# A change to a kernel

A Trainium2 kernel in raw Bass. Each change is traced through the code before it is run; then its result is given, and at the end why.

## The inputs

From the reference program:

~~~python
kernel_name = 'mk_seq_preln_d2_jaxref_r8_32ae03'
~~~

The reference program's inputs, by name, type and shape:

~~~text
L0_attn_x: float32 [8, 256, 256]
L0_attn_W: float32 [256, 256]
L0_attn_g1: float32 [16]
L0_attn_g2: float32 [16]
L0_attn_g3: float32 [16]
L0_ffn_gate_w: float32 [4, 256]
L0_ffn_w1: float32 [4, 512, 256]
L0_ffn_w3: float32 [4, 512, 256]
L0_ffn_w2: float32 [4, 256, 512]
L0_ffn_sw1: float32 [256, 256]
L0_ffn_sw3: float32 [256, 256]
L0_ffn_sw2: float32 [256, 256]
L1_attn_Wk: float32 [256, 256]
L1_attn_Wv: float32 [256, 256]
L1_attn_Wr: float32 [256, 256]
L1_attn_Wo: float32 [256, 256]
L1_attn_tm_k: float32 [1, 1, 256]
L1_attn_tm_v: float32 [1, 1, 256]
L1_attn_tm_r: float32 [1, 1, 256]
L1_attn_time_decay: float32 [256]
L1_attn_time_first: float32 [256]
L1_attn_ln_g: float32 [256]
L1_attn_ln_b: float32 [256]
L1_ffn_gate_w: float32 [8, 256]
L1_ffn_gate_b: float32 [8]
L1_ffn_w1: float32 [8, 512, 256]
L1_ffn_b1: float32 [8, 512]
L1_ffn_w2: float32 [8, 256, 256]
L1_ffn_b2: float32 [8, 256]
~~~

## The kernel

This version passes the check below. Parts that the changes do not touch are left out, as marked.

~~~python
from contextlib import ExitStack, contextmanager
import numpy as np
import concourse.bass as bass
from concourse import mybir
ALU = mybir.AluOpType
ACT = mybir.ActivationFunctionType
F32 = mybir.dt.float32
F32R = mybir.dt.float32r
AX_X = mybir.AxisListType.X
P = 128
B, T, D = 8, 256, 256
TOK = B * T
NT = TOK // P
KB = D // P
S = T // P
NH, DH = 16, 16
NP = NH // 2
LN_EPS = 1e-5
# ... lines 19 to 21 left out
def at_least(eng, semaphore, value):
    if not (isinstance(value, int) and value <= 0):
        eng.wait_ge(semaphore, value)
# ... lines 25 to 29 left out
        last = pe.matmul(out, lhs(a, k), rhs(c, k), start=(n == 0), stop=(n == len(steps) - 1))
    return last
def aggregate(dve, m, aggr_done):
    for t in range(NT):
        last = dve.bn_aggr(m.mv[:, t, :], m.bn6[:, t, :])
    last.then_inc(aggr_done, 1)
    dve.wait_ge(aggr_done, 1)
class Names:
    pass
def shared_memory(nc, ctx):
    m = Names()
    sb = lambda name, shape, dt=F32: ctx.enter_context(nc.sbuf_tensor(name, shape, dt))
    m.x_res = sb("x_res", [P, NT, D])
    m.ident = sb("ident", [P, P])
    m.bn6 = sb("bn6", [P, NT, 6])
    m.mv = sb("mv", [P, NT, 2])
    m.var_eps = sb("var_eps", [P, NT])
    m.rstd = sb("rstd", [P, NT])
    m.neg_half = sb("neg_half", [P, 512])
# ... lines 49 to 51 left out
    m.count_up = sb("count_up", [P, P])
    m.group_starts = sb("group_starts", [P, NT])
    m.token = sb("token", [P, 2 * NT])
    m.neg_row = sb("neg_row", [P, 1])
    m.expert_less = {tag: sb(f"expert_less_{tag}", [P, e]) for tag, e in (("f0", 4), ("f1", 8))}
    m.banks = ctx.enter_context(nc.psum_tensor("banks", [P, 8, 512], F32))
    return m
def setup_phase(nc, m, A, ctx):
    I32 = mybir.dt.int32
    ints = {n: ctx.enter_context(nc.sbuf_tensor(f"int_{n}", [P, w], I32)) for n, w in
            (("count_up", P), ("group_starts", NT), ("token", 2 * NT), ("neg_row", 1), ("f0", 4), ("f1", 8))}
    iota_done = nc.alloc_semaphore("iota_done")
    upper_ready = nc.alloc_semaphore("upper_ready")
    x_here, id_zero, id_ready, half_ready, bn_done, aggr_done, eps_done, rstd_done = (
        nc.alloc_semaphore(n) for n in
        ("x_here", "id_zero", "id_ready", "half_ready", "bn_done", "aggr_done", "eps_done", "rstd_done"))
    block = ctx.enter_context(nc.Block())
    @block.sync
    def _(sp):
        x_tiles = A["L0_attn_x"].rearrange("(t p) d -> p t d", p=P)
        for half in range(2):
            sp.dma_start(m.x_res[:, half * NT // 2:(half + 1) * NT // 2, :],
                         x_tiles[:, half * NT // 2:(half + 1) * NT // 2, :]).then_inc(x_here, 16)
    @block.gpsimd
    def _(pool):
        pool.memset(m.ident[:], 0.0).then_inc(id_zero, 1)
        pool.memset(m.neg_half[:], -0.5).then_inc(half_ready, 1)
        pool.wait_ge(id_zero, 1)
        pool.affine_select(out=m.ident[:], in_=m.ident[:], compare_op=ALU.not_equal, fill=1.0, base=0,
                           pattern=[[-1, P]], channel_multiplier=1).then_inc(id_ready, 1)
        pool.memset(m.ones[:], 1.0).then_inc(upper_ready, 1)
        pool.wait_ge(upper_ready, 1)
        pool.affine_select(out=m.upper[:], in_=m.ones[:], compare_op=ALU.is_ge, fill=0.0, base=-1,
# ... lines 85 to 91 stand in the diff
        pool.wait_ge(half_ready, 1)
        pool.wait_ge(eps_done, 1)
        pool.tensor_tensor(m.rstd[:], m.var_eps[:], m.neg_half[:, 0:NT], ALU.pow).then_inc(rstd_done, 1)
    @block.vector
    def _(dve):
        dve.wait_ge(iota_done, 6)
        dve.wait_ge(upper_ready, 1)
        for name, to in (("count_up", m.count_up), ("group_starts", m.group_starts), ("token", m.token),
                         ("neg_row", m.neg_row), ("f0", m.expert_less["f0"]), ("f1", m.expert_less["f1"])):
            dve.tensor_copy(to[:], ints[name][:])
        dve.tensor_copy(m.ones_r[:], m.ones[:])
        dve.wait_ge(x_here, 32)
        for t in range(NT):
            last = dve.bn_stats(m.bn6[:, t, :], m.x_res[:, t, :])
        last.then_inc(bn_done, 1)
        dve.wait_ge(bn_done, 1)
        aggregate(dve, m, aggr_done)
        dve.tensor_scalar(m.var_eps[:], m.mv[:, :, 1], LN_EPS, None, ALU.add).then_inc(eps_done, 1)
def attention_phase(nc, m, A, ctx):
    SMALL_BOUND = 60.0
    sb = lambda name, shape, dt=F32: ctx.enter_context(nc.sbuf_tensor(name, shape, dt))
    sem = lambda name: nc.alloc_semaphore(name)
# ... lines 114 to 136 left out
    (loaded, gaps_zero, whi_done, w_split, gq_step, gq_ready, xn_ready, xt_in_psum, xth, xtl, w_ready, sq_done,
# ... lines 138 to 140 left out
     max_found, max_ready, turned_in_psum, turned_ready) = (
        sem("a_" + n) for n in
# ... lines 143 to 219 left out
        for step in (w.split_y, w.project, w.add):
# ... lines 221 to 228 left out
    class Work:
# ... lines 230 to 243 left out
        def rows(self, b, g, z): pass
# ... lines 245 to 248 left out
    block = ctx.enter_context(nc.Block())
    @block.sync
    def _(sp):
        sp.dma_start(wt_stage[:], A["L0_attn_WT"].rearrange("(k p) n -> p k n", p=P)).then_inc(loaded, 16)
        sp.dma_start(w_stage[:], A["L0_attn_W"].rearrange("(k p) n -> p k n", p=P)).then_inc(loaded, 16)
        for g, name in ((g1, "L0_attn_g1"), (g2, "L0_attn_g2"), (g3, "L0_attn_g3")):
            sp.dma_start(g[:], A[name].rearrange("(o d) -> o d", o=1).broadcast_to([P, DH])).then_inc(loaded, 16)
    @block.tensor
    def _(pe):
        class PE(Work):
# ... lines 259 to 276 left out
            def ahead(self, b, p, z):
# ... lines 278 to 282 left out
                for j, st in enumerate((qst, kst)):
                    for s in range(S):
                        rows = st[:, z, s * NH + 2 * p:s * NH + 2 * p + 2, :, :]
# ... lines 286 to 321 left out
            def rows(self, b, g, z):
                pe.wait_ge(outt_ready, 4 * b + g + 1)
                for s in range(S):
                    last = pe.transpose(yraw(g)[:, s * P:(s + 1) * P], outt[:, g % 2, s * P:(s + 1) * P], m.ident[:])
                last.then_inc(yraw_in_psum, 1)
# ... lines 327 to 347 left out
    def _(act):
# ... lines 349 to 404 left out
    def _(dve):
        class Dve(Work):
# ... lines 407 to 423 left out
            def head_norm(self, b, z):
# ... lines 425 to 427 left out
                wide = lambda g: g[:].unsqueeze(1).broadcast_to([P, S * NH, DH])
                dve.tensor_tensor(u[:], tr.rearrange("p (h d) -> p h d", d=DH),
                                  rr[:].unsqueeze(2).broadcast_to([P, S * NH, DH]), ALU.mult).then_inc(u_ready, 1)
                dve.wait_ge(u_ready, b + 1)
                dve.tensor_tensor(q[:], u[:], wide(gq), ALU.mult).then_inc(q_done, 1)
                at_least(dve, av_done, NP * (b - 1))
                dve.tensor_tensor(vv[:, z, :, 0, :], u[:], wide(g3), ALU.mult).then_inc(v_ready, 1)
            def stack_low(self, b, z):
                at_least(dve, qk_in_psum, NP * (b - 1))
                dve.wait_ge(kh_done, b + 1)
                dve.tensor_tensor(kst[:, z, :, 1, :], u[:], f32(kst[:, z, :, 0, :]), ALU.subtract).then_inc(kst_ready, 1)
                dve.wait_ge(qh_done, b + 1)
                dve.tensor_tensor(qst[:, z, :, 2, :], q[:], f32(qst[:, z, :, 0, :]), ALU.subtract).then_inc(qst_ready, 1)
# ... lines 441 to 449 left out
            def now(self, b, p, z):
# ... lines 451 to 461 left out
                dve.tensor_tensor(v2[:, :, :, 1, :], v1[:, :, :, 0, :],
                                  r2.unsqueeze(3).broadcast_to([P, S, 2, DH]), ALU.mult).then_inc(vr_ready, 1)
            def rows(self, b, g, z):
                dve.wait_ge(yraw_in_psum, 4 * b + g + 1)
                at_least(dve, ytok_done, 4 * b + g)
                raw = yraw(g).rearrange("p (s h r d) -> p s h r d", s=S, h=4, r=2)
                r4 = rs[:, z, 4 * g * S:4 * (g + 1) * S].rearrange("p (h s) -> p s h", s=S)
                dve.tensor_tensor(ytmp[:], raw[:, :, :, 0, :], r4.unsqueeze(3).broadcast_to([P, S, 4, DH]),
                                  ALU.mult).then_inc(ytmp_done, 1)
                dve.wait_ge(ytmp_done, 4 * b + g + 1)
                dve.tensor_tensor(ytok[:, z, :, 4 * g * DH:4 * (g + 1) * DH].rearrange("p s (h d) -> p s h d", d=DH),
                                  raw[:, :, :, 1, :], ytmp[:], ALU.add).then_inc(ytok_done, 1)
            def split_y(self, b):
                dve.wait_ge(yth, b + 1)
                dve.tensor_tensor(yt_lo[:], tr, f32(yt_hi[:]), ALU.subtract).then_inc(ytl, 1)
            def add(self, b):
                dve.wait_ge(proj_done, b + 1)
                two = m.x_res[:, bass.ds(S * b, S), :]
                dve.tensor_tensor(two, two, tr.rearrange("p (s c) -> p s c", s=S), ALU.add).then_inc(x1_done, 1)
# ... lines 481 to 485 left out
                last.then_inc(bn_done, 1)
        steps = [0]
        def then(ins):
            steps[0] += 1
            ins.then_inc(gq_step, 1)
            dve.wait_ge(gq_step, steps[0])
# ... lines 492 to 501 left out
        dve.tensor_tensor(w_lo[:], w_stage[:], f32(w_hi[:]), ALU.subtract).then_inc(w_split, 1)
        dve.wait_ge(gaps_zero, 1)
        either(dve, Dve)
        dve.wait_ge(bn_done, B)
        aggregate(dve, m, aggr_done)
        dve.tensor_scalar(m.var_eps[:], m.mv[:, :, 1], LN_EPS, None, ALU.add).then_inc(eps_done, 1)
    @block.gpsimd
    def _(pool):
        class Pool(Work):
            def squares(self, b):
                pool.wait_ge(mse_done, b + 1)
                at_least(pool, u_ready, b)
                pool.tensor_tensor(rr[:], ms_eps[:], m.neg_half[:, 0:S * NH], ALU.pow).then_inc(rr_ready, 1)
        pool.memset(vv[:, :, :, 1, :], 0.0)
        pool.memset(vs[:], 0.0)
        pool.memset(f32(qst[:, :, :, 3, :]), 0.0)
        pool.memset(f32(kst[:, :, :, 3, :]), 0.0).then_inc(gaps_zero, 1)
        schedule(pool, Pool(False))
        pool.wait_ge(eps_done, 1)
        pool.tensor_tensor(m.rstd[:], m.var_eps[:], m.neg_half[:, 0:NT], ALU.pow).then_inc(rstd_done, 1)
class Mixture:
    def __init__(self, tag, experts, hidden, gated, shared, slope, lin_bias):
        self.tag, self.experts, self.hidden, self.shared = tag, experts, hidden, shared
        self.gated = gated
        self.slope = slope
# ... lines 527 to 532 stand in the diff
    k.w13 = [[sb(f"w13_{part}{kb}", [P, v.experts, 2 * v.hidden], F32R) for kb in range(KB)] for part in ("hi", "lo")]
# ... lines 534 to 547 stand in the diff
    HSB = HS // P
    sb = lambda name, shape, dt=F32: ctx.enter_context(nc.sbuf_tensor(f"{v.tag}r_{name}", shape, dt))
    sem = lambda name: nc.alloc_semaphore(f"{v.tag}r_{name}")
    xn = sb("xn", [P, 2, S, D])
    xt_hi, xt_lo = sb("xt_hi", [P, 2, KB, S * P], F32R), sb("xt_lo", [P, 2, KB, S * P], F32R)
# ... lines 553 to 555 left out
    w_shapes = ((KB, 2 * v.hidden), (v.hb, D))
# ... lines 557 to 564 left out
    if v.lin_bias:
        bias_stage1, bias_stage2 = sb("bias1", [2, E, 2 * v.hidden]), sb("bias2", [2, E, D])
    (small_here, shared_here, xn_ready, stored0, stored1, xt_in_psum, xth, xtl, lg_in_psum, lg_done, up_done,
     th_done, s1_done, h_done, hh_done, hl_done, down_done, added, hi_done, lo_done, gate_done, bias_done) = (
        sem(n) for n in
        "small_here shared_here xn_ready stored0 stored1 xt_in_psum xth xtl lg_in_psum lg_done up_done "
        "th_done s1_done h_done hh_done hl_done down_done added hi_done lo_done gate_done bias_done".split())
    stage_here, w_hi_done, w_lo_done = ({key: sem(f"{n}{key[0]}{key[1]}") for key in stages}
                                        for n in ("stage_here", "w_hi_done", "w_lo_done"))
# ... lines 574 to 580 stand in the diff
    C = B
    def schedule(eng, w):
        def slot(c, z, half):
            at = c if isinstance(c, int) else 1
            if v.shared and at > 0:
# ... lines 586 to 614 left out
    block = ctx.enter_context(nc.Block())
    small = 16 * (1 + 3 * bool(v.lin_bias))
    @block.sync
    def _(sp):
        sp.dma_start(gate_stage[:], A["gateT"].rearrange("(k p) n -> p k n", p=P)).then_inc(small_here, 16)
        if v.lin_bias:
            sp.dma_start(gate_b[:], A["gate_b"].rearrange("(o d) -> o d", o=1).broadcast_to([P, E])).then_inc(small_here, 16)
            sp.dma_start(bias_stage1[:], A["b1"].rearrange("(o e) n -> o e n", o=1).broadcast_to([2, E, 2 * v.hidden])).then_inc(small_here, 16)
            sp.dma_start(bias_stage2[:], A["b2"].rearrange("(o e) n -> o e n", o=1).broadcast_to([2, E, D])).then_inc(small_here, 16)
        if v.shared:
            sp.dma_start(s13_stage[:], A["s13T"].rearrange("(k p) n -> p k n", p=P)).then_inc(shared_here, 16)
            sp.dma_start(s2_stage[:], A["s2T"].rearrange("(k p) n -> p k n", p=P)).then_inc(shared_here, 16)
# ... lines 627 to 633 stand in the diff
                    return
                for kind in w_kinds[z]:
                    if not first:
                        sp.wait_ge(w_lo_done[kind, z], half + 1)
                    sp.dma_start(stages[kind, z][:].unsqueeze(1), w_dram[kind][:, expert_at(c + 2, half + 1), :, :]).then_inc(stage_here[kind, z], 16)
        Sp().weights(-2, 0, -1, first=True)
        Sp().weights(-1, 1, -1, first=True)
# ... lines 641 to 649 stand in the diff
    def _(pe):
        class PE(Work):
            def turn(self, c, z):
                pe.wait_ge(xn_ready, c + 1)
                at_least(pe, xth, c)
                at_least(pe, xtl, c)
                for kb in range(KB):
                    for s in range(S):
                        last = pe.transpose(m.banks[:, 0, (kb * S + s) * P:(kb * S + s + 1) * P],
# ... lines 659 to 695 left out
    def _(act):
        class Act(Work):
            def turn(self, c, z):
                act.wait_ge(xt_in_psum, c + 1)
                at_least(act, up_done, c - 1)
                act.activation(xt_hi[:, z].rearrange("p k t -> p (k t)"), m.banks[:, 0, :], ACT.Copy).then_inc(xth, 1)
            def products(self, c, z):
                if v.shared:
                    act.wait_ge(up_done, c + 1)
                    at_least(act, s1_done, c - 1)
                    act.activation(th[:, z], m.banks[:, 2 + 2 * z, :], ACT.Tanh, scale=v.slope / 2).then_inc(th_done, 1)
            def second_h(self, c, z):
                act.wait_ge(h_done, c + 1)
                at_least(act, down_done, c)
                act.activation(h_hi[:, z].rearrange("p k t -> p (k t)"), h[:, z], ACT.Copy).then_inc(hh_done, 1)
# ... lines 711 to 717 left out
        if v.shared:
            act.wait_ge(shared_here, 32)
            act.activation(s13_hi[:], s13_stage[:], ACT.Copy)
            act.activation(s2_hi[:], s2_stage[:], ACT.Copy).then_inc(hi_done, 1)
        schedule(act, Act())
    @block.vector
    def _(dve):
        class Dve(Work):
            def norm(self, c, z, half):
                at_least(dve, xt_in_psum, c - 1)
                if not (isinstance(c, int) and c < 2):
                    dve.wait_ge(stored[z], 16 * half)
# ... lines 730 to 734 left out
            def turn(self, c, z):
                dve.wait_ge(xth, c + 1)
                at_least(dve, up_done, c - 1)
                dve.tensor_tensor(xt_lo[:, z].rearrange("p k t -> p (k t)"), m.banks[:, 0, :],
                                  f32(xt_hi[:, z]).rearrange("p k t -> p (k t)"), ALU.subtract).then_inc(xtl, 1)
            def products(self, c, z):
# ... lines 741 to 743 left out
                if v.lin_bias:
                    ins = dve.tensor_tensor(out, lg, gate_b[:].unsqueeze(2).broadcast_to([P, E, S]), ALU.add)
                else:
                    ins = dve.tensor_copy(out, lg)
                ins.then_inc(lg_done, 1)
# ... lines 749 to 757 left out
            def second_h(self, c, z):
                dve.wait_ge(hh_done, c + 1)
                at_least(dve, down_done, c)
                dve.tensor_tensor(h_lo[:, z].rearrange("p k t -> p (k t)"), h[:, z],
                                  f32(h_hi[:, z]).rearrange("p k t -> p (k t)"), ALU.subtract).then_inc(hl_done, 1)
            def down(self, c, z):
                dve.wait_ge(down_done, c + 1)
                two = m.x_res[:, bass.ds(S * c, S), :]
                dve.tensor_tensor(two, two, m.banks[:, 6 + z, :].rearrange("p (s c) -> p s c", s=S), ALU.add).then_inc(added, 1)
# ... lines 767 to 776 left out
        dve.tensor_tensor(gate_lo[:], gate_stage[:], f32(gate_hi[:]), ALU.subtract).then_inc(gate_done, 1)
        if v.lin_bias:
            flat = lambda t: t[0:2].rearrange("p e n -> p (e n)")
            dve.wait_ge(bias_zero, 1)
# ... lines 781 to 788 left out
        if v.shared:
            dve.wait_ge(hi_done, 1)
            dve.tensor_tensor(s13_lo[:], s13_stage[:], f32(s13_hi[:]), ALU.subtract)
            dve.tensor_tensor(s2_lo[:], s2_stage[:], f32(s2_hi[:]), ALU.subtract).then_inc(lo_done, 1)
        schedule(dve, Dve())
def rank_phase(nc, m, v, k, ctx):
    E, NTL = v.experts, v.tiles
    I32, F16 = mybir.dt.int32, mybir.dt.float16
    sb = lambda name, shape, dt=F32: ctx.enter_context(nc.sbuf_tensor(f"{v.tag}k_{name}", shape, dt))
    sem = lambda name: nc.alloc_semaphore(f"{v.tag}k_{name}")
# ... lines 799 to 802 left out
    total = sb("total", [P, NT])
    count, before, zeros = sb("count", [P, E, NT]), sb("before", [P, E, NT]), sb("zeros", [P, E * NT])
    upto_here = sb("upto_here", [P, E, NT])
    ne, full, group_end, base = sb("ne", [P, E]), sb("full", [P, E, NT]), sb("group_end", [P, E]), sb("base", [P, E])
    groups_of = sb("groups_of", [P, E])
# ... lines 808 to 818 stand in the diff
    block = ctx.enter_context(nc.Block())
    @block.gpsimd
    def _(pool):
        pool.memset(zeros[:], 0.0).then_inc(zeros_ready, 1)
    @block.scalar
    def _(act):
# ... lines 825 to 830 stand in the diff
        flat = both[:].rearrange("p e t -> p (e t)")
        pe.matmul(m.banks[:, 0, 0:E * NT], m.upper[:], flat, start=True, stop=True)
# ... lines 833 to 841 stand in the diff
        def then(ins):
            done[0] += 1
            ins.then_inc(step, 1)
            dve.wait_ge(step, done[0])
        source = lg
        for c in range(2):
            then(dve.tensor_reduce(mx[:, c, :], e_last(source[:]), AX_X, ALU.max))
            then(dve.tensor_tensor(eq[:], source[:], over_e(mx[:, c, :]), ALU.is_equal))
# ... lines 850 to 858 left out
        dve.tensor_tensor(diff[:], mx[:, 1, :], mx[:, 0, :], ALU.subtract).then_inc(ranked, 1)
        dve.wait_ge(ranked, 1)
        dve.tensor_tensor(eq[:], lg[:], over_e(mx[:, 0, :]), ALU.subtract).then_inc(picks, 1)
# ... lines 862 to 868 left out
        dve.wait_ge(listed, 1)
        dve.wait_ge(zeros_ready, 1)
# ... lines 871 to 874 left out
        then(dve.tensor_tensor(ne[:], upto_here[:, :, NT - 1], before[:, :, 0], ALU.subtract))
# ... lines 876 to 878 left out
        then(dve.tensor_tensor(base[:], group_end[:], groups_of[:], ALU.subtract))
        then(dve.scalar_tensor_tensor(out=base[:], in0=base[:], scalar=float(P), in1=before[:, :, 0],
                                      op0=ALU.mult, op1=ALU.subtract))
        then(dve.tensor_tensor(flat(rank), m.banks[:, 0, 0:E * NT], flat(before), ALU.add))
        then(dve.tensor_tensor(rank[:], rank[:], over_t(base[:]), ALU.add))
# ... lines 884 to 922 stand in the diff
    lin = lambda t: up_banks(t)[:, HID:2 * HID]
    x_turned = lambda t: m.banks[:, 4 + t % 2, 0:D]
    h_turned = m.banks[:, 6, 0:HID]
    y_psum = m.banks[:, 7, 0:D]
    def schedule(w):
# ... lines 928 to 930 left out
        for t in range(NTL):
            if t + 2 < NTL:
                w.turn_x(t + 2)
            if t + 1 < NTL:
                w.up(t + 1)
            w.turn_h(t)
            if t > 0:
                w.down(t - 1)
        w.down(NTL - 1)
# ... lines 940 to 956 stand in the diff
            expert = {}
            def turn_x(self, t):
                pe.wait_ge(gathered[t % GB], 16 * (t // GB + 1))
                at_least(pe, xtl, t - 1)
                for kb in range(KB):
                    last = pe.transpose(x_turned(t)[:, kb * P:(kb + 1) * P], xg[:, t % GB, kb * P:(kb + 1) * P], m.ident[:])
# ... lines 963 to 1000 left out
    def _(act):
        class Act:
            def turn_x(self, t):
                act.wait_ge(xt_in_psum, t + 1)
                at_least(act, up_done, t - 1)
                act.activation(xt_hi[:, t % 2, :], x_turned(t), ACT.Copy).then_inc(xth, 1)
            def up(self, t):
                act.wait_ge(up_done, t + 1)
                at_least(act, s1_done, t - 1)
                act.activation(th[:, t % 2, :], glu(t), ACT.Tanh, scale=v.slope / 2).then_inc(th_done, 1)
            def turn_h(self, t):
                act.wait_ge(ht_in_psum, t + 1)
                at_least(act, down_done, t - 1)
# ... lines 1014 to 1022 stand in the diff
    def _(dve):
        class Dve:
            def turn_x(self, t):
                dve.wait_ge(xth, t + 1)
                at_least(dve, up_done, t - 1)
                dve.tensor_tensor(xt_lo[:, t % 2, :], x_turned(t), f32(xt_hi[:, t % 2, :]), ALU.subtract).then_inc(xtl, 1)
            def up(self, t):
                dve.wait_ge(th_done, t + 1)
                at_least(dve, h_done, t - 1)
                dve.scalar_tensor_tensor(out=s1[:, t % 2, :], in0=th[:, t % 2, :], scalar=1.0, in1=glu(t), op0=ALU.add,
                                         op1=ALU.mult).then_inc(s1_done, 1)
                dve.wait_ge(s1_done, t + 1)
                at_least(dve, ht_in_psum, t - 1)
                dve.scalar_tensor_tensor(out=h[:, t % 2, :], in0=lin(t), scalar=float(v.lin_bias), in1=s1[:, t % 2, :],
                                         op0=ALU.add, op1=ALU.mult).then_inc(h_done, 1)
            def turn_h(self, t):
                dve.wait_ge(hth, t + 1)
                at_least(dve, down_done, t - 1)
                dve.scalar_tensor_tensor(out=ht_lo[:, t % 2, :], in0=h_turned, scalar=0.5, in1=f32(ht_hi[:, t % 2, :]),
# ... lines 1042 to 1055 stand in the diff
        for t in range(NT):
            at_least(pool, both_added, t - GB + 1)
            for c in range(2):
# ... lines 1059 to 1067 stand in the diff
            z, x_t = t % GB, m.x_res[:, t, :]
            for c in range(2):
                dve.wait_ge(gathered[z][c], 16 * (t // GB + 1))
                ins = dve.scalar_tensor_tensor(out=x_t, in0=y[:, z, c, :], scalar=k.weight[:, c, t:t + 1], in1=x_t,
                                               op0=ALU.mult, op1=ALU.add)
                if c == 0:
                    ins.then_inc(one_added, 1)
# ... lines 1075 to 1094 stand in the diff
    sem = lambda name: nc.alloc_semaphore("r_" + name)
    w_stage, w_mixed = sb("w_stage", [P, 4, KB, D]), sb("w_mixed", [P, 3, 2, KB, D])
    w_hi, w_lo = sb("w_hi", [P, 3, 2, KB, D], F32R), sb("w_lo", [P, 3, 2, KB, D], F32R)
    wo_hi, wo_lo = sb("wo_hi", [P, KB, D], F32R), sb("wo_lo", [P, KB, D], F32R)
    tm, tm_less = sb("tm", [P, 3, KB]), sb("tm_less", [P, 3, KB])
# ... lines 1100 to 1108 left out
        sb(n, [P, EB, T]) for n in ("dif", "f2v", "e2v", "e1a", "num", "den", "rden", "wkv", "c", "sq", "lnv", "rw"))
    ve, rstd = sb("ve", [P, S]), sb("rstd", [P, S])
# ... lines 1111 to 1115 left out
    done = {n: sem(n) for n in names.split()}
# ... lines 1117 to 1184 left out
    block = ctx.enter_context(nc.Block())
    @block.sync
    def _(sp):
        for i, n in enumerate("kvro"):
            sp.dma_start(w_stage[:, i], A[f"W{n}T"].rearrange("(k p) n -> p k n", p=P)).then_inc(done["loaded"], 16)
        for i, n in enumerate("kvr"):
            sp.dma_start(tm[:, i, :], A[f"tm_{n}"].rearrange("(k p) -> p k", p=P),
                         allow_slow_non_contiguous=True).then_inc(done["loaded"], 16)
        for t, n in ((decay, "time_decay"), (first, "time_first"), (gain, "ln_g"), (shift, "ln_b")):
            sp.dma_start(t[:], A[n].rearrange("(k p) -> p k", p=P), allow_slow_non_contiguous=True).then_inc(done["loaded"], 16)
    @block.tensor
    def _(pe):
# ... lines 1197 to 1252 left out
    def _(act):
        class Act(Work):
# ... lines 1255 to 1259 left out
            def products(self, b, z, kinds):
                at_least(act, done["wkv_done"], b - 1)
                at_least(act, done["rw_done"], b - 1)
                for kind in kinds:
                    to, func, scale = ((ks, ACT.Copy, 1.0), (vs, ACT.Copy, 1.0), (th, ACT.Tanh, 0.5))[kind]
# ... lines 1265 to 1286 left out
    def _(dve):
        class Dve(Work):
# ... lines 1289 to 1319 left out
                def then(ins, name):
                    ins.then_inc(done[name], 1)
                    dve.wait_ge(done[name], b + 1)
# ... lines 1323 to 1331 left out
                def then(ins, name):
                    ins.then_inc(done[name], 1)
                    dve.wait_ge(done[name], b + 1)
# ... lines 1335 to 1342 left out
            def centre(self, b):
                dve.wait_ge(done["mean_done"], b + 1)
                at_least(dve, done["sq_done"], b)
                dve.tensor_tensor(c[:], wkv[:], m.banks[:, 4, 0:T].unsqueeze(1).broadcast_to([P, EB, T]),
                                  ALU.subtract).then_inc(done["c_done"], 1)
            def epsilon(self, b):
                dve.wait_ge(done["var_done"], b + 1)
                at_least(dve, done["rstd_done"], b)
                dve.tensor_scalar(ve[:], m.banks[:, 5, 0:S], LN_EPS, None, ALU.add).then_inc(done["ve_done"], 1)
            def norm(self, b, z):
                dve.wait_ge(done["spread"], b + 1)
                dve.tensor_tensor(lnv[:], c[:], m.banks[:, 7, 0:T].unsqueeze(1).broadcast_to([P, EB, T]), ALU.mult).then_inc(done["t_done"], 1)
# ... lines 1355 to 1363 left out
            def second_rw(self, b):
                dve.wait_ge(done["rwh"], b + 1)
                at_least(dve, done["out_done"], b)
                dve.tensor_tensor(rw_lo[:], rw[:], f32(rw_hi[:]), ALU.subtract).then_inc(done["rwl"], 1)
            def add(self, b):
                dve.wait_ge(done["out_done"], b + 1)
                two = m.x_res[:, bass.ds(S * b, S), :]
                dve.tensor_tensor(two, two, m.banks[:, 6, :].rearrange("p (s c) -> p s c", s=S), ALU.add).then_inc(done["x_done"], 1)
# ... lines 1372 to 1376 left out
                last.then_inc(done["bn_done"], 1)
# ... lines 1378 to 1390 left out
        dve.tensor_tensor(w_lo[:], w_mixed[:], f32(w_hi[:]), ALU.subtract).then_inc(done["wlo"], 1)
        dve.tensor_tensor(wo_lo[:], w_stage[:, 3], f32(wo_hi[:]), ALU.subtract).then_inc(done["wlo"], 1)
        dve.wait_ge(done["edges"], 1)
        schedule(dve, Dve())
        dve.wait_ge(done["bn_done"], B)
        aggregate(dve, m, done["aggr_done"])
        dve.tensor_scalar(m.var_eps[:], m.mv[:, :, 1], LN_EPS, None, ALU.add).then_inc(done["eps_done"], 1)
    @block.gpsimd
    def _(pool):
        class Pool(Work):
            def vary(self, b):
                pool.wait_ge(done["ve_done"], b + 1)
                at_least(pool, done["spread"], b)
                pool.tensor_tensor(rstd[:], ve[:], m.neg_half[:, 0:S], ALU.pow).then_inc(done["rstd_done"], 1)
# ... lines 1405 to 1422 left out
        pool.wait_ge(done["eps_done"], 1)
        pool.tensor_tensor(m.rstd[:], m.var_eps[:], m.neg_half[:, 0:NT], ALU.pow).then_inc(done["next_rstd"], 1)
# ... lines 1425 to 1439 left out
    before = nc.snapshot_sems()
# ... lines 1441 to 1444 left out
def mixture_layer(nc, m, A, v, out=None):
    with ExitStack() as layer:
        k = mixture_memory(nc, v, layer)
        with phase(nc) as scope:
            router_phase(nc, m, A, v, k, scope)
        with phase(nc) as scope:
            rank_phase(nc, m, v, k, scope)
# ... lines 1452 to 1458 stand in the diff
    halves = lambda a: np.concatenate([a[:, 0::2], a[:, 1::2]], axis=1)
    a = {
        "L0_attn_x": i["L0_attn_x"].reshape(TOK, D),
        "L0_attn_W": i["L0_attn_W"], "L0_attn_WT": turned(i["L0_attn_W"]),
        "L0_attn_g1": i["L0_attn_g1"], "L0_attn_g2": i["L0_attn_g2"], "L0_attn_g3": i["L0_attn_g3"],
        "f0_gateT": turned(i["L0_ffn_gate_w"]),
        "f0_w13T": turned(np.concatenate([i["L0_ffn_w1"], i["L0_ffn_w3"]], axis=1)),
# ... lines 1466 to 1477 left out
def kernel(**inputs):
# ... lines 1479 to 1482 left out
    A = {name[3:]: nc.dram_tensor(name, a.shape, mybir.dt.from_np(a.dtype), kind="ExternalInput").ap()
# ... lines 1484 to 1488 left out
~~~

## The check

Each version is built for the chip and then run in the instruction-level simulator with its race detector on. The run must end, and the outputs must be finite and agree with the reference within bounds. A version can fail by a data race, a semaphore race, a deadlock, NaN or inf, wrong values, a read of memory that it has not written, or a refusal by the build. The simulator fills memory that was never written with NaN and refuses most reads of bytes that still belong to an earlier tile.

## Change 1, to the kernel above

~~~diff
--- before.py
+++ after.py
@@ -85,7 +85,7 @@
                            pattern=[[1, P]], channel_multiplier=-1).then_inc(upper_ready, 1)
         pool.iota(ints["count_up"][:], [[1, P]], base=0, channel_multiplier=0).then_inc(iota_done, 1)
         pool.iota(ints["group_starts"][:], [[P, NT]], base=0, channel_multiplier=0).then_inc(iota_done, 1)
-        pool.iota(ints["token"][:], [[0, 2], [P, NT]], base=0, channel_multiplier=1).then_inc(iota_done, 1)
+        pool.iota(ints["token"][:], [[0, 2], [P, NT]], base=-TOK, channel_multiplier=1).then_inc(iota_done, 1)
         pool.iota(ints["neg_row"][:], [[0, 1]], base=0, channel_multiplier=-1).then_inc(iota_done, 1)
         pool.iota(ints["f0"][:], [[1, 4]], base=-4, channel_multiplier=0).then_inc(iota_done, 1)
         pool.iota(ints["f1"][:], [[1, 8]], base=-8, channel_multiplier=0).then_inc(iota_done, 1)
@@ -527,6 +527,7 @@
         self.lin_bias = lin_bias
         self.tiles = 2 * NT + experts - 1
         self.hb = hidden // P
+        self.planes = shared
 def mixture_memory(nc, v, ctx):
     k = Names()
     sb = lambda name, shape, dt=F32: ctx.enter_context(nc.sbuf_tensor(f"{v.tag}_{name}", shape, dt))
@@ -534,14 +535,16 @@
     k.w2 = [[sb(f"w2_{part}{hb}", [P, v.experts, D], F32R) for hb in range(v.hb)] for part in ("hi", "lo")]
     k.logits = sb("logits", [P, v.experts, NT])
     k.weight = sb("weight", [P, 2, NT])
-    k.pos = sb("pos", [P, 2, NT], mybir.dt.int32)
-    k.row_of = sb("row_of", [P, 2 * NT], mybir.dt.uint32)
     k.token_of = sb("token_of", [P, v.tiles], mybir.dt.uint32)
+    if v.planes:
+        k.slot_of = sb("slot_of", [P, v.tiles], mybir.dt.uint32)
+    else:
+        k.row_of = sb("row_of", [P, 2 * NT], mybir.dt.uint32)
     k.expert_of = sb("expert_of", [P, v.tiles], mybir.dt.int32)
     if v.lin_bias:
         k.b1, k.b2 = sb("b1", [P, v.experts, 2 * v.hidden], F32R), sb("b2", [P, v.experts, D], F32R)
-    k.xn_dram = nc.dram_tensor(f"{v.tag}_xn", [TOK, D], F32).ap()
-    k.y_dram = nc.dram_tensor(f"{v.tag}_y", [v.tiles * P, D], F32).ap()
+    k.xn_dram = nc.dram_tensor(f"{v.tag}_xn", [TOK + 1, D], F32).ap()
+    k.y_dram = nc.dram_tensor(f"{v.tag}_y", [2 * TOK + P if v.planes else v.tiles * P, D], F32).ap()
     return k
 def router_phase(nc, m, A, v, k, ctx):
     E, HS = v.experts, 256
@@ -574,7 +577,8 @@
     stored = (stored0, stored1)
     if not v.shared:
         up_done = lg_in_psum
-    bias_zero = sem("bias_zero")
+    bias_zero, spare_zero, spare_stored = (sem(n) for n in ("bias_zero", "spare_zero", "spare_stored"))
+    spare = sb("spare", [1, D])
     w_dram = (A["w13T"].rearrange("e (k p) n -> p e k n", p=P), A["w2T"].rearrange("e (k p) n -> p e k n", p=P))
     w_parts = (k.w13, k.w2)
     expert_at = lambda c, half: bass.ds(half if 2 * E == B else c, 1)
@@ -627,7 +631,7 @@
         class Sp(Work):
             def norm(self, c, z, half):
                 sp.wait_ge(xn_ready, c + 1)
-                sp.dma_start(k.xn_dram.rearrange("(c s p) d -> c p s d", s=S, p=P)[bass.ds(c, 1)].rearrange("c p s d -> p (c s) d"),
+                sp.dma_start(k.xn_dram[0:TOK].rearrange("(c s p) d -> c p s d", s=S, p=P)[bass.ds(c, 1)].rearrange("c p s d -> p (c s) d"),
                              xn[:, z]).then_inc(stored[z], 16)
             def weights(self, c, z, half, first=False):
                 if isinstance(c, int) and c >= C - 2:
@@ -641,9 +645,13 @@
         schedule(sp, Sp())
         for z in range(2):
             sp.wait_ge(stored[z], 16 * C // 2)
-    if v.lin_bias:
-        @block.gpsimd
-        def _(pool):
+        sp.wait_ge(spare_zero, 1)
+        sp.dma_start(k.xn_dram[TOK:TOK + 1], spare[:]).then_inc(spare_stored, 16)
+        sp.wait_ge(spare_stored, 16)
+    @block.gpsimd
+    def _(pool):
+        pool.memset(spare[:], 0.0).then_inc(spare_zero, 1)
+        if v.lin_bias:
             pool.memset(f32(k.b1[:]), 0.0)
             pool.memset(f32(k.b2[:]), 0.0).then_inc(bias_zero, 1)
     @block.tensor
@@ -808,11 +816,12 @@
     rank, picked, posf = sb("rank", [P, E, NT]), sb("picked", [P, E, NT]), sb("posf", [P, 2, NT])
     tile_i, row_i = sb("tile_i", [P, 2 * NT], I32), sb("row_i", [P, 2 * NT], I32)
     tile_f, row_f = sb("tile_f", [P, 2 * NT]), sb("row_f", [P, 2 * NT])
-    tile_oh, tile_tok = sb("tile_oh", [P, 2 * NT, NTL]), sb("tile_tok", [P, 2 * NT, NTL], F16)
+    tile_oh, tile_tok = sb("tile_oh", [P, 2 * NT, NTL]), sb("tile_tok", [P, 2 * NT, 2, NTL], F16)
+    pos_i, unused = sb("pos_i", [P, 2, NT], I32), sb("unused", [P, NTL])
     row_oh = sb("row_oh", [P, 2 * NT, P], F16)
     passed, ef = sb("passed", [P, NTL, E]), sb("ef", [P, NTL])
-    step, scalar_step, picks, ranked, rows_ready, listed, zeros_ready = (
-        sem(n) for n in "step scalar_step picks ranked rows_ready listed zeros_ready".split())
+    step, scalar_step, picks, ranked, rows_ready, listed, zeros_ready, tiles_known, first_plane = (
+        sem(n) for n in "step scalar_step picks ranked rows_ready listed zeros_ready tiles_known first_plane".split())
     e_last = lambda ap: ap.rearrange("p e t -> p t e")
     over_e = lambda ap: ap.unsqueeze(1).broadcast_to([P, E, NT])
     over_t = lambda ap: ap.unsqueeze(2).broadcast_to([P, E, NT])
@@ -825,6 +834,9 @@
         act.wait_ge(picks, 1)
         act.activation(ex[:], eq[:], ACT.Exp).then_inc(scalar_step, 1)
         act.activation(ex2[:], diff[:], ACT.Exp).then_inc(scalar_step, 1)
+        if v.planes:
+            act.wait_ge(tiles_known, 1)
+            act.activation(tile_tok[:, 0:NT, 1, :], tile_oh[:, 0:NT, :], ACT.Copy, scale=-1.0).then_inc(first_plane, 1)
     @block.tensor
     def _(pe):
         pe.wait_ge(ranked, 1)
@@ -833,9 +845,15 @@
         pe.matmul(m.banks[:, 1, 0:E * NT], m.ones[:], flat, start=True, stop=True).then_inc(listed, 1)
         pe.wait_ge(rows_ready, 1)
         for j in range(2 * NT):
-            last = pe.matmul(m.banks[:, 2, 0:NTL], row_oh[:, j, :], tile_tok[:, j, :],
+            last = pe.matmul(m.banks[:, 2, 0:NTL], row_oh[:, j, :], tile_tok[:, j, 0, :],
                              start=(j == 0), stop=(j == 2 * NT - 1))
         last.then_inc(listed, 1)
+        if v.planes:
+            pe.wait_ge(first_plane, 1)
+            for j in range(NT):
+                last = pe.matmul(m.banks[:, 3, 0:NTL], row_oh[:, j, :], tile_tok[:, j, 1, :],
+                                 start=(j == 0), stop=(j == NT - 1))
+            last.then_inc(listed, 1)
     @block.vector
     def _(dve):
         done = [0]
@@ -884,39 +902,51 @@
         for c in range(2):
             then(dve.tensor_tensor(picked[:], rank[:], oh[:, c], ALU.mult))
             then(dve.tensor_reduce(posf[:, c, :], e_last(picked[:]), AX_X, ALU.add))
-        dve.tensor_copy(k.row_of[:], posf[:].rearrange("p c t -> p (c t)"))
-        then(dve.tensor_copy(k.pos[:], posf[:]))
-        pos = k.pos[:].rearrange("p c t -> p (c t)")
+        if not v.planes:
+            dve.tensor_copy(k.row_of[:], posf[:].rearrange("p c t -> p (c t)"))
+        then(dve.tensor_copy(pos_i[:], posf[:]))
+        pos = pos_i[:].rearrange("p c t -> p (c t)")
         dve.tensor_scalar(tile_i[:], pos, 7, None, ALU.arith_shift_right)
         then(dve.tensor_scalar(row_i[:], pos, P - 1, None, ALU.bitwise_and))
         dve.tensor_copy(tile_f[:], tile_i[:])
         then(dve.tensor_copy(row_f[:], row_i[:]))
         wide = lambda ap, n: ap.unsqueeze(2).broadcast_to([P, 2 * NT, n])
+        dve.tensor_tensor(tile_oh[:], wide(tile_f[:], NTL),
+                          m.count_up[:, 0:NTL].unsqueeze(1).broadcast_to([P, 2 * NT, NTL]), ALU.is_equal).then_inc(tiles_known, 1)
         dve.tensor_tensor(row_oh[:], wide(row_f[:], P), m.count_up[:].unsqueeze(1).broadcast_to([P, 2 * NT, P]), ALU.is_equal)
-        then(dve.tensor_tensor(tile_oh[:], wide(tile_f[:], NTL),
-                               m.count_up[:, 0:NTL].unsqueeze(1).broadcast_to([P, 2 * NT, NTL]), ALU.is_equal))
-        dve.tensor_tensor(tile_tok[:], tile_oh[:], wide(m.token[:], NTL), ALU.mult).then_inc(rows_ready, 1)
+        dve.wait_ge(tiles_known, 1)
+        dve.tensor_tensor(tile_tok[:, :, 0, :], tile_oh[:], wide(m.token[:], NTL), ALU.mult).then_inc(rows_ready, 1)
         then(dve.tensor_tensor(passed[:], group_end[:].unsqueeze(1).broadcast_to([P, NTL, E]),
                                m.count_up[:, 0:NTL].unsqueeze(2).broadcast_to([P, NTL, E]), ALU.is_le))
         then(dve.tensor_reduce(ef[:], passed[:], AX_X, ALU.add))
         then(dve.tensor_scalar(ef[:], ef[:], float(E - 1), None, ALU.min))
         then(dve.tensor_copy(k.expert_of[:], ef[:]))
         dve.wait_ge(listed, 2)
-        then(dve.tensor_copy(k.token_of[:], m.banks[:, 2, 0:NTL]))
+        token, plane = m.banks[:, 2, 0:NTL], m.banks[:, 3, 0:NTL]
+        then(dve.tensor_scalar(k.token_of[:], token, float(TOK), None, ALU.add))
+        if v.planes:
+            then(dve.scalar_tensor_tensor(out=unused[:], in0=token, scalar=0.0, in1=m.neg_row[:].broadcast_to([P, NTL]),
+                                          op0=ALU.is_equal, op1=ALU.mult))
+            dve.wait_ge(listed, 3)
+            then(dve.scalar_tensor_tensor(out=unused[:], in0=plane, scalar=float(TOK), in1=unused[:],
+                                          op0=ALU.mult, op1=ALU.subtract))
+            then(dve.scalar_tensor_tensor(out=k.slot_of[:], in0=unused[:], scalar=2.0 * TOK, in1=token,
+                                          op0=ALU.add, op1=ALU.add))
 def expert_phase(nc, m, v, k, ctx):
     HB, NTL, HID = v.hb, v.tiles, v.hidden
-    GB = 4
+    GB, YB = 6, 4
     sb = lambda name, shape, dt=F32: ctx.enter_context(nc.sbuf_tensor(f"{v.tag}x_{name}", shape, dt))
     sem = lambda name: nc.alloc_semaphore(f"{v.tag}x_{name}")
     xg = sb("xg", [P, GB, D])
     xt_hi, xt_lo = sb("xt_hi", [P, 2, KB * P], F32R), sb("xt_lo", [P, 2, KB * P], F32R)
     th, s1, h = (sb(n, [P, 2, HID]) for n in ("th", "s1", "h"))
     ht_hi, ht_lo = sb("ht_hi", [P, 2, HID], F32R), sb("ht_lo", [P, 2, HID], F32R)
-    yout = sb("yout", [P, GB, D])
+    yout = sb("yout", [P, YB, D])
     (xt_in_psum, xth, xtl, up_done, th_done, s1_done, h_done, ht_in_psum, hth, htl, down_done, y_done) = (
         sem(n) for n in
         "xt_in_psum xth xtl up_done th_done s1_done h_done ht_in_psum hth htl down_done y_done".split())
-    gathered, stored = ([sem(f"{n}{z}") for z in range(GB)] for n in ("gathered", "stored"))
+    gathered, stored = [sem(f"gathered{z}") for z in range(GB)], [sem(f"stored{z}") for z in range(YB)]
+    scattered = sem("scattered")
     U = 2 * HID // 512
     up_banks = lambda t: m.banks[:, U * (t % 2):U * (t % 2) + U, :].rearrange("p b n -> p (b n)")
     glu = lambda t: up_banks(t)[:, 0:HID]
@@ -940,17 +970,30 @@
     block = ctx.enter_context(nc.Block())
     @block.gpsimd
     def _(pool):
-        for t in range(NTL):
+        def gather(t):
             at_least(pool, xt_in_psum, t - GB + 1)
             pool.indirect_dma_start(xg[:, t % GB, :], None, k.xn_dram,
                                     bass.IndirectOffsetOnAxis(ap=k.token_of[:, t:t + 1], axis=0)).then_inc(gathered[t % GB], 16)
-    @block.sync
-    def _(sp):
+        for t in range(GB):
+            gather(t)
         for t in range(NTL):
-            sp.wait_ge(y_done, t + 1)
-            sp.dma_start(k.y_dram.rearrange("(t p) d -> p t d", p=P)[:, t, :], yout[:, t % GB, :]).then_inc(stored[t % GB], 16)
-        for z in range(GB):
-            sp.wait_ge(stored[z], 16 * ((NTL - z + GB - 1) // GB))
+            if v.planes:
+                pool.wait_ge(y_done, t + 1)
+                at_least(pool, scattered, 16 * t)
+                pool.indirect_dma_start(k.y_dram, bass.IndirectOffsetOnAxis(ap=k.slot_of[:, t:t + 1], axis=0),
+                                        yout[:, t % YB, :], None).then_inc(scattered, 16)
+            if t + GB < NTL:
+                gather(t + GB)
+        if v.planes:
+            pool.wait_ge(scattered, 16 * NTL)
+    if not v.planes:
+        @block.sync
+        def _(sp):
+            for t in range(NTL):
+                sp.wait_ge(y_done, t + 1)
+                sp.dma_start(k.y_dram.rearrange("(t p) d -> p t d", p=P)[:, t, :], yout[:, t % YB, :]).then_inc(stored[t % YB], 16)
+            for z in range(YB):
+                sp.wait_ge(stored[z], 16 * ((NTL - z + YB - 1) // YB))
     @block.tensor
     def _(pe):
         class PE:
@@ -1014,9 +1057,11 @@
                 act.activation(ht_hi[:, t % 2, :], h_turned, ACT.Copy, scale=0.5).then_inc(hth, 1)
             def down(self, t):
                 act.wait_ge(down_done, t + 1)
-                if t >= GB:
-                    act.wait_ge(stored[t % GB], 16 * (t // GB))
-                act.activation(yout[:, t % GB, :], y_psum, ACT.Copy).then_inc(y_done, 1)
+                if v.planes:
+                    at_least(act, scattered, 16 * (t - YB + 1))
+                elif t >= YB:
+                    act.wait_ge(stored[t % YB], 16 * (t // YB))
+                act.activation(yout[:, t % YB, :], y_psum, ACT.Copy).then_inc(y_done, 1)
         act.preload_act_table(ACT.Tanh)
         schedule(Act())
     @block.vector
@@ -1042,14 +1087,14 @@
                                          op0=ALU.mult, op1=ALU.subtract).then_inc(htl, 1)
             def down(self, t): pass
         schedule(Dve())
-def combine_phase(nc, m, A, v, k, ctx, out=None):
+def gather_phase(nc, m, v, k, out, ctx):
     GB = 4
     sb = lambda name, shape, dt=F32: ctx.enter_context(nc.sbuf_tensor(f"{v.tag}c_{name}", shape, dt))
     sem = lambda name: nc.alloc_semaphore(f"{v.tag}c_{name}")
     y = sb("y", [P, GB, 2, D])
     gathered = [[sem(f"gathered{z}{c}") for c in range(2)] for z in range(GB)]
-    one_added, both_added, stored, bn_done, aggr_done, eps_done, rstd_done = (
-        sem(n) for n in "one_added both_added stored bn_done aggr_done eps_done rstd_done".split())
+    one_added, both_added, stored = (
+        sem(n) for n in "one_added both_added stored".split())
     block = ctx.enter_context(nc.Block())
     @block.gpsimd
     def _(pool):
@@ -1059,9 +1104,6 @@
                 pool.indirect_dma_start(y[:, t % GB, c, :], None, k.y_dram,
                                         bass.IndirectOffsetOnAxis(ap=k.row_of[:, c * NT + t:c * NT + t + 1], axis=0)
                                         ).then_inc(gathered[t % GB][c], 16)
-        if out is None:
-            pool.wait_ge(eps_done, 1)
-            pool.tensor_tensor(m.rstd[:], m.var_eps[:], m.neg_half[:, 0:NT], ALU.pow).then_inc(rstd_done, 1)
     @block.vector
     def _(dve):
         for t in range(NT):
@@ -1075,20 +1117,58 @@
                     dve.wait_ge(one_added, t + 1)
                 else:
                     ins.then_inc(both_added, 1)
-            if out is None:
-                dve.wait_ge(both_added, t + 1)
-                dve.bn_stats(m.bn6[:, t, :], x_t).then_inc(bn_done, 1)
-        if out is None:
-            dve.wait_ge(bn_done, NT)
-            aggregate(dve, m, aggr_done)
-            dve.tensor_scalar(m.var_eps[:], m.mv[:, :, 1], LN_EPS, None, ALU.add).then_inc(eps_done, 1)
     @block.sync
     def _(sp):
-        if out is not None:
-            for t in range(NT):
-                sp.wait_ge(both_added, t + 1)
-                sp.dma_start(out.rearrange("(t p) d -> p t d", p=P)[:, t, :], m.x_res[:, t, :]).then_inc(stored, 16)
-            sp.wait_ge(stored, 16 * NT)
+        for t in range(NT):
+            sp.wait_ge(both_added, t + 1)
+            sp.dma_start(out.rearrange("(t p) d -> p t d", p=P)[:, t, :], m.x_res[:, t, :]).then_inc(stored, 16)
+        sp.wait_ge(stored, 16 * NT)
+def planes_phase(nc, m, v, k, ctx):
+    sb = lambda name, shape, dt=F32: ctx.enter_context(nc.sbuf_tensor(f"{v.tag}c_{name}", shape, dt))
+    sem = lambda name: nc.alloc_semaphore(f"{v.tag}c_{name}")
+    y = sb("y", [P, 2, NT, D])
+    here = [[sem(f"here{c}{b}") for b in range(B)] for c in range(2)]
+    weighed = [sem(f"weighed{c}") for c in range(2)]
+    first_added, added, bn_done, aggr_done, eps_done, rstd_done = (
+        sem(n) for n in "first_added added bn_done aggr_done eps_done rstd_done".split())
+    rows = lambda dram, b: dram[S * P * b:S * P * (b + 1)].rearrange("(s p) d -> p s d", p=P)
+    block = ctx.enter_context(nc.Block())
+    @block.scalar
+    def _(act):
+        for b in range(B):
+            act.dma_start(y[:, 1, S * b:S * b + S, :], rows(k.y_dram[TOK:2 * TOK], b)).then_inc(here[1][b], 16)
+        for b in range(B):
+            for c in range(2):
+                act.wait_ge(here[c][b], 16)
+                for t in range(S * b, S * b + S):
+                    last = act.activation(y[:, c, t, :], y[:, c, t, :], ACT.Copy, scale=k.weight[:, c, t:t + 1])
+                last.then_inc(weighed[c], 1)
+    @block.gpsimd
+    def _(pool):
+        for b in range(B):
+            two = slice(S * b, S * b + S)
+            pool.wait_ge(weighed[0], b + 1)
+            pool.tensor_tensor(m.x_res[:, two, :], m.x_res[:, two, :], y[:, 0, two, :], ALU.add).then_inc(first_added, 1)
+        pool.wait_ge(eps_done, 1)
+        pool.tensor_tensor(m.rstd[:], m.var_eps[:], m.neg_half[:, 0:NT], ALU.pow).then_inc(rstd_done, 1)
+    @block.vector
+    def _(dve):
+        for b in range(B):
+            two = slice(S * b, S * b + S)
+            dve.wait_ge(weighed[1], b + 1)
+            dve.wait_ge(first_added, b + 1)
+            dve.tensor_tensor(m.x_res[:, two, :], m.x_res[:, two, :], y[:, 1, two, :], ALU.add).then_inc(added, 1)
+            dve.wait_ge(added, b + 1)
+            for t in range(S * b, S * b + S):
+                last = dve.bn_stats(m.bn6[:, t, :], m.x_res[:, t, :])
+            last.then_inc(bn_done, 1)
+        dve.wait_ge(bn_done, B)
+        aggregate(dve, m, aggr_done)
+        dve.tensor_scalar(m.var_eps[:], m.mv[:, :, 1], LN_EPS, None, ALU.add).then_inc(eps_done, 1)
+    @block.sync
+    def _(sp):
+        for b in range(B):
+            sp.dma_start(y[:, 0, S * b:S * b + S, :], rows(k.y_dram[0:TOK], b)).then_inc(here[0][b], 16)
 def rwkv_phase(nc, m, A, ctx):
     EB = KB
     sb = lambda name, shape, dt=F32: ctx.enter_context(nc.sbuf_tensor("r_" + name, shape, dt))
@@ -1452,7 +1532,10 @@
         with phase(nc) as scope:
             expert_phase(nc, m, v, k, scope)
         with phase(nc) as scope:
-            combine_phase(nc, m, A, v, k, scope, out)
+            if v.planes:
+                planes_phase(nc, m, v, k, scope)
+            else:
+                gather_phase(nc, m, v, k, out, scope)
 def laid_out(inputs):
     i = {name: np.asarray(a) for name, a in inputs.items()}
     turned = lambda a: np.swapaxes(a, -1, -2)
~~~

### Trace

1. Hunks, in order.
- `setup_phase`: `ints["token"]` base 0 becomes `-TOK`.
- `Mixture`: new `self.planes = shared`.
- `mixture_memory`: `k.pos` goes; `k.slot_of` or `k.row_of` by `planes`; `xn_dram` gets one row more; `y_dram` has 2*TOK+P rows for planes.
- `router_phase`: `spare`, `spare_zero`, `spare_stored`; the store is limited to `[0:TOK]`; the Pool block is now always present.
- `rank_phase`: `tile_tok` gets two planes; `pos_i`, `unused`, `tiles_known`, `first_plane`; ACT writes plane 1; PE uses bank 3; DVE computes `slot_of`.
- `expert_phase`: `GB` 6, `YB` 4, `scattered`; Pool scatters for planes.
- `combine_phase` splits into `gather_phase` and `planes_phase`; `mixture_layer` chooses.

2. Token values. The iota gives p + 128t - 2048, from -2048 (p=0, t=0) to -1 (p=127, t=15), and the same again for the second choice. `tile_tok` is F16. Does -2048 fit? Integers of magnitude up to 2048 are exact there, so yes. `dve.tensor_tensor(tile_tok[:, :, 0, :], ...)` gives one nonzero per (j, partition). Each (row, tile) of the matmul has at most one contributor, so bank 2 holds token-2048, or a zero where no pair sits. No real token gives 0.
`token_of` = bank 2 + 2048 lies in 0..2047, or 2048 if unused. `xn_dram` has 2049 rows, so row 2048 is in bounds.

3. Who writes row 2048? `pool.memset(spare[:], 0.0).then_inc(spare_zero, 1)`, then SP `wait_ge(spare_zero, 1)`, the DMA to `xn_dram[TOK:TOK + 1]`, and `wait_ge(spare_stored, 16)`. Shapes are [1,256] on both sides. The gathers come two phases later. In the bias mixture the memsets of `b1` and `b2` follow the new one on the same queue and `bias_zero` stays on the last; nothing waits on a count that moved.

4. Rank ordering. `tile_oh` is written with `then_inc(tiles_known, 1)`, the only increment. ACT and DVE each wait for 1. `tile_f` and `row_f` precede it, closed by `then(dve.tensor_copy(row_f...))`. `row_oh` has no increment of its own; PE reads it after `rows_ready`, which the later `tile_tok` instruction raises. The Trainium skill's PSUM page calls the VectorE queue strict FIFO, so that later completion covers `row_oh`.

5. Do ACT's `tile_tok[:, 0:NT, 1, :]` and DVE's `tile_tok[:, :, 0, :]` collide? Per partition plane 0 of j occupies elements 2j*NTL to 2j*NTL+NTL-1, and plane 1 the next NTL. With NTL=35 these are bytes 140j..140j+69 and 140j+70..140j+139. They interleave but share no byte. PE's plane 0 reads `tile_tok[:, j, 0, :]`, disjoint also. Plane 1 is read after `pe.wait_ge(first_plane, 1)`, and only j < 16, which is what ACT wrote. Bytes are disjoint, so no order is needed.

6. PSUM. Bank 3 is written by PE while DVE may read bank 2 for `token_of`; different banks do not collide. `listed` goes 1, 2, 3, all from PE in issue order, and matmuls complete in program order. DVE waits 2 before reading bank 2 and 3 before bank 3. Each accumulation starts with `start=(j == 0)` in its own bank.

7. Slot arithmetic. Step one: `unused` = (token==0) * neg_row = -p if unused, else zero. Step two: plane*2048 - unused; plane is -1 for a first choice. First choice: -2048; second: 0; unused: p. Step three adds 4096 and token.
- First choice, token n: -2048+4096+n-2048 = n, 0..2047.
- Second: 2048+n, up to 4095.
- Unused: 4096+p, up to 4223.
`y_dram` has 4224 rows. Minus zero still equals zero. Each instruction has at most one PSUM input; the in-place `unused` has identical access patterns and `then` orders each link. `neg_row` is written in setup.

8. Does every row 0..4095 get written? Each token has two pairs in separate planes, and 35 tiles hold them (32+4-1). Indices within one scatter are unique: distinct pairs, or 4096+p with distinct p. Rows 4096+p may recur between scatters; `at_least(pool, scattered, 16 * t)` makes each scatter wait for all earlier ones, so they are serial and no wait is met by a mixture of increments.

9. Deadlock in `expert_phase`? Gathers 0..5 have thresholds -5..0, so no wait. Trip t=0: Pool waits `y_done` 1, which needs down(0). In `schedule` that runs in trip t=1, after turn_x(3); gather 3 is already issued. Then gather(6) waits `xt_in_psum` 1, already met. Middle t=10: y_done 11 needs turn_x(13); gathers up to 15 are out. Late: t=28 issues gather(34); t=34 needs down(34) only. ACT: down(4) waits `scattered` 16, scatter 0, which Pool issued after `y_done` 1. No cycle.
The slot `yout[:, t % YB]` is rewritten after scatter t-4 is done. `xg` slot t%6 is overwritten after tile t-6 is transposed. PE uses `gathered[t % GB]`, 16*(t//GB+1), which follows the new GB; each semaphore has one gather in flight, because the next waits for the transpose of the earlier.
The direct path keeps `stored` with `YB` throughout.

10. `planes_phase`. `here[c][b]` has one DMA each. The (s p) rearrangement puts token 128(2b+s)+p at t=2b+s, matching `x_res`. ACT scales in place after the wait, with [P,1] scales, allowed by the ScalarE page. `weighed[c]` is incremented once per b on the last of two FIFO activations. Pool adds plane 0 after `weighed[0]`; both operands are SBUF. DVE waits `weighed[1]` and `first_added` b+1 before touching the same `x_res` slice; then `added`, then `bn_stats`. Pool working on b+1 touches other tiles. Last: `bn_done` 8, `aggregate`, `eps_done`, `rstd`. No leftover wait on removed semaphores.

11. Is `out` right for each branch? `planes = shared`; `planes_phase` writes no output. `f0_w13T` joins w1 and w3 as separate arrays, which suits the shared mixture coming first, while interleaved halves and biases suit the last. The calls are left out, so this is not fully closed, but the shown lines agree.

12. Space. `y` is 2*16*256*4 = 32768 bytes, against 8192 earlier, in a phase without router stages. `spare` adds 1 KiB to the router; the total cannot be formed as lines are left out.

13. Weighing. No failure was met. The riskiest new access is reading `y_dram` rows 0..4095 after scatters, closed by the slot arithmetic and `pool.wait_ge(scattered, 16 * NTL)`; next is the interleaved `tile_tok` write, closed by disjoint bytes. The forecast is a pass.

Verdict before the run: it passes the check (chance of passing: 87 in 100).

### Result

The version passed the check. It also gave the right result on a Trainium2 chip.

## Why change 1 passed

A near version failed with a data race:

~~~text
RaceCondition: Single-core race (core 0)
WRITE(f0_y) without proper synchronization with prior op WRITE(f0_y) that updates f0x_scattered1 to 144, but this WRITE only waited on f0x_scattered1 >= 128 since its last clear or decrement (9 increments before that are not counted). Both are SDMA packets (numbered per (queue, engine) ring, over the whole run, in the order their producers registered them): prior is packet #68 on SWDGE queue 0 (qPoolDynamic) engine 3; current is packet #69 on SWDGE queue 0 (qPoolDynamic) engine 3: same ring (engine 3), but no packet from #68 up to (not including) #69 carries DMB or WB, and a bit on the later p [cut]
[cut]
~~~

From that version to this one (the hunks that bear on the fault; 11 others are left out):

~~~diff
--- before.py
+++ after.py
@@ -936,5 +946,6 @@
         sem(n) for n in
         "xt_in_psum xth xtl up_done th_done s1_done h_done ht_in_psum hth htl down_done y_done".split())
-    gathered, scattered = [sem(f"gathered{z}") for z in range(GB)], [sem(f"scattered{z}") for z in range(YB)]
+    gathered, stored = [sem(f"gathered{z}") for z in range(GB)], [sem(f"stored{z}") for z in range(YB)]
+    scattered = sem("scattered")
     U = 2 * HID // 512
     up_banks = lambda t: m.banks[:, U * (t % 2):U * (t % 2) + U, :].rearrange("p b n -> p (b n)")
@@ -967,11 +978,21 @@
             gather(t)
         for t in range(NTL):
-            pool.wait_ge(y_done, t + 1)
-            pool.indirect_dma_start(k.y_dram, bass.IndirectOffsetOnAxis(ap=k.slot_of[:, t:t + 1], axis=0),
-                                    yout[:, t % YB, :], None).then_inc(scattered[t % YB], 16)
+            if v.planes:
+                pool.wait_ge(y_done, t + 1)
+                at_least(pool, scattered, 16 * t)
+                pool.indirect_dma_start(k.y_dram, bass.IndirectOffsetOnAxis(ap=k.slot_of[:, t:t + 1], axis=0),
+                                        yout[:, t % YB, :], None).then_inc(scattered, 16)
             if t + GB < NTL:
                 gather(t + GB)
-        for z in range(YB):
-            pool.wait_ge(scattered[z], 16 * ((NTL - z + YB - 1) // YB))
+        if v.planes:
+            pool.wait_ge(scattered, 16 * NTL)
+    if not v.planes:
+        @block.sync
+        def _(sp):
+            for t in range(NTL):
+                sp.wait_ge(y_done, t + 1)
+                sp.dma_start(k.y_dram.rearrange("(t p) d -> p t d", p=P)[:, t, :], yout[:, t % YB, :]).then_inc(stored[t % YB], 16)
+            for z in range(YB):
+                sp.wait_ge(stored[z], 16 * ((NTL - z + YB - 1) // YB))
     @block.tensor
     def _(pe):
@@ -1037,6 +1058,8 @@
             def down(self, t):
                 act.wait_ge(down_done, t + 1)
-                if t >= YB:
-                    act.wait_ge(scattered[t % YB], 16 * (t // YB))
+                if v.planes:
+                    at_least(act, scattered, 16 * (t - YB + 1))
+                elif t >= YB:
+                    act.wait_ge(stored[t % YB], 16 * (t // YB))
                 act.activation(yout[:, t % YB, :], y_psum, ACT.Copy).then_inc(y_done, 1)
         act.preload_act_table(ACT.Tanh)
~~~

The place most likely to break is the set of dump rows for unused slots. An unused row p of any tile gets `slot_of` = 4096 + p, so two tiles that both have row p unused scatter to the same row of `f0_y`. Nothing in the indices keeps the two writes apart; only a wait does.

In the near version the scatters used four semaphores, `scattered[t % YB]`, and Pool waited only for `y_done` before each. The writer of yout slot t%4 had waited for scatter t-4, so scatters t-3 to t-1 could still be in flight. The message shows this: a WRITE(f0_y) follows another that brings `f0x_scattered1` to 144, and it had waited only for 128. With 16 per scatter, 144 is the ninth on that semaphore, tile 33. The later write is likely tile 34, the last one.

The passing version has one `scattered` and `at_least(pool, scattered, 16 * t)`, so scatter 34 waits for 544, all 34 earlier ones. The deciding rule is the DMA page's: the writes of two DMAs through the same engine are not ordered, and the full completion count is the order. The message agrees, naming the same ring with no DMB or WB.

Colliding dump rows are never read: `planes_phase` reads rows 0 to 4095.

The trace in hindsight. Step 8 decided it: it saw that rows 4096+p may recur between scatters and closed that with `at_least(pool, scattered, 16 * t)`, the line the near version lacked. Recounted: 35 tiles, slots up to 4223 in 4224 rows, tokens -2048 to -1, and interleaved bytes 140j to 140j+139 all hold. Step 11 rested on left-out lines, the calls of `mixture_layer`; the pass settles that the branch with `out` is used rightly, and also the space question of step 12. The chip run gave the right result as well.

To carry over. When a store at fixed rows becomes an indirect scatter with shared dump rows, check that each scatter waits for the full completion count of every earlier one that can hit the same row, since queue order on one DMA ring does not order the writes.
